# Per-head hand-over of the q/k high and low parts between ScalarE and VectorE, with a reslotted last q group, group-norm averages and final attention chunk

A Trainium2 kernel in raw Bass, reviewed for correctness before it was run.

## The reference

~~~python
import numpy as np
import jax
import jax.numpy as jnp
def _softmax(x, axis=-1):
    return jax.nn.softmax(x, axis=axis)
def _gelu(x):
    return jax.nn.gelu(x, approximate=True)
def _silu(x):
    return jax.nn.silu(x)
def _sigmoid(x):
    return jax.nn.sigmoid(x)
def _layernorm(x, axis=-1, eps=1e-5):
    m = jnp.mean(x, axis=axis, keepdims=True)
    v = jnp.var(x, axis=axis, keepdims=True)
    return (x - m) / jnp.sqrt(v + eps)
def _scatter_add(tgt, idx, src, axis=0):
    return tgt.at[idx].add(src)
def _segment_sum(src, seg, n):
    return jax.ops.segment_sum(src, seg, n)
kernel_name = 'mk_conv_seq_d1_conv_nchw512_12d9b1'
def setup_inputs(seed: int = 0):
    np.random.seed(seed)
    _w = jnp.asarray
    def _rec_inputs():
        import jax
        import jax.numpy as jnp
        _gk = jax.random.key(seed)
        x = 7.22e-05 + 1 * jax.random.normal(jax.random.fold_in(_gk, 1), (16, 512, 32, 32), jnp.float32)
        return x
    x = _rec_inputs()
    def _L0_conv_setup():
        import jax, jax.numpy as jnp
        import numpy as np
        NUM_GROUPS = 32
        NUM_HEADS = 8
        EPS = 1e-05
        def _group_norm(x, w, b):
            B, C, L = x.shape
            g = NUM_GROUPS
            xg = x.reshape(B, g, C // g, L)
            mean = jnp.mean(xg, axis=(2, 3), keepdims=True)
            var = jnp.var(xg, axis=(2, 3), keepdims=True)
            xn = ((xg - mean) * jax.lax.rsqrt(var + EPS)).reshape(B, C, L)
            return xn * w[None, :, None] + b[None, :, None]
        key = jax.random.key(seed)
        ks = jax.random.split(key, 4)
        b, c, h, w = (16, 512, 32, 32)
        x = jax.random.normal(ks[0], (b, c, h, w), dtype=jnp.float32)
        gn_w = jnp.ones((c,), dtype=jnp.float32)
        gn_b = jnp.zeros((c,), dtype=jnp.float32)
        qkv_w = jax.random.normal(ks[1], (3 * c, c), dtype=jnp.float32) * (1.0 / np.sqrt(c))
        qkv_b = jnp.zeros((3 * c,), dtype=jnp.float32)
        proj_w = jax.random.normal(ks[2], (c, c), dtype=jnp.float32) * (1.0 / np.sqrt(c))
        proj_b = jnp.zeros((c,), dtype=jnp.float32)
        return {'x': x, 'gn_w': gn_w, 'gn_b': gn_b, 'qkv_w': qkv_w, 'qkv_b': qkv_b, 'proj_w': proj_w, 'proj_b': proj_b}
    _L0_conv_all = _L0_conv_setup()
    _L0_conv_in = {k: v for k, v in _L0_conv_all.items() if k in ('gn_w', 'gn_b', 'qkv_w', 'qkv_b', 'proj_w', 'proj_b', )}
    del _L0_conv_all
    return {
        "x": x,
        "L0_conv_gn_w": _L0_conv_in["gn_w"],
        "L0_conv_gn_b": _L0_conv_in["gn_b"],
        "L0_conv_qkv_w": _L0_conv_in["qkv_w"],
        "L0_conv_qkv_b": _L0_conv_in["qkv_b"],
        "L0_conv_proj_w": _L0_conv_in["proj_w"],
        "L0_conv_proj_b": _L0_conv_in["proj_b"],
    }
def reference(x, L0_conv_gn_w, L0_conv_gn_b, L0_conv_qkv_w, L0_conv_qkv_b, L0_conv_proj_w, L0_conv_proj_b):
    import jax
    import jax.numpy as jnp
    def _L0_conv_ref(x, gn_w, gn_b, qkv_w, qkv_b, proj_w, proj_b):
        import jax, jax.numpy as jnp
        import numpy as np
        NUM_GROUPS = 32
        NUM_HEADS = 8
        EPS = 1e-05
        def _group_norm(x, w, b):
            B, C, L = x.shape
            g = NUM_GROUPS
            xg = x.reshape(B, g, C // g, L)
            mean = jnp.mean(xg, axis=(2, 3), keepdims=True)
            var = jnp.var(xg, axis=(2, 3), keepdims=True)
            xn = ((xg - mean) * jax.lax.rsqrt(var + EPS)).reshape(B, C, L)
            return xn * w[None, :, None] + b[None, :, None]
        b, c, h, w = x.shape
        L = h * w
        xr = x.reshape(b, c, L)
        xn = _group_norm(xr, gn_w, gn_b)
        qkv = jnp.einsum('oc,bcl->bol', qkv_w, xn) + qkv_b[None, :, None]
        q, k, v = jnp.split(qkv, 3, axis=1)
        H = NUM_HEADS
        ch = c // H
        bs = b * H
        q = q.reshape(bs, ch, L)
        k = k.reshape(bs, ch, L)
        v = v.reshape(bs, ch, L)
        scale = 1.0 / np.sqrt(np.sqrt(ch))
        weight = jnp.einsum('bct,bcs->bts', q * scale, k * scale)
        weight = jax.nn.softmax(weight.astype(jnp.float32), axis=-1).astype(weight.dtype)
        a = jnp.einsum('bts,bcs->bct', weight, v)
        a = a.reshape(b, c, L)
        a = jnp.einsum('oc,bcl->bol', proj_w, a) + proj_b[None, :, None]
        return (xr + a).reshape(b, c, h, w)
    def _gn(v, G=32, eps=1e-5):
        B_, C_, H_, W_ = v.shape
        g = v.reshape(B_, G, C_ // G, H_, W_)
        m = jnp.mean(g, axis=(2, 3, 4), keepdims=True)
        s = jnp.var(g, axis=(2, 3, 4), keepdims=True)
        return ((g - m) / jnp.sqrt(s + eps)).reshape(v.shape)
    def _ln_c(v, eps=1e-6):
        m = jnp.mean(v, axis=1, keepdims=True)
        s = jnp.var(v, axis=1, keepdims=True)
        return (v - m) / jnp.sqrt(s + eps)
    def _ln_t(v, eps=1e-5):
        m = jnp.mean(v, axis=-1, keepdims=True)
        s = jnp.var(v, axis=-1, keepdims=True)
        return (v - m) / jnp.sqrt(s + eps)
    def _to_tokens(v):
        B_, C_, H_, W_ = v.shape
        return v.reshape(B_, C_, H_ * W_).transpose(0, 2, 1)
    def _from_tokens(t, like):
        B_, C_, H_, W_ = like.shape
        return t.transpose(0, 2, 1).reshape(B_, C_, H_, W_)
    x = _L0_conv_ref(x, L0_conv_gn_w, L0_conv_gn_b, L0_conv_qkv_w, L0_conv_qkv_b, L0_conv_proj_w, L0_conv_proj_b)
    return x
_drawn_inputs = setup_inputs
def setup_inputs(seed=0):
    import zlib
    import numpy as np
    out = dict(_drawn_inputs(seed))
    spreads = {'L0_conv_gn_w': (1.0, 0.6),
     'L0_conv_gn_b': (0.0, 0.1),
     'L0_conv_qkv_b': (0.0, 0.1),
     'L0_conv_proj_b': (0.0, 0.1)}
    factors = {}
    for name, (base, spread) in spreads.items():
        noise = np.random.default_rng([zlib.crc32(name.encode()), seed]).standard_normal(out[name].shape)
        drawn = base * np.exp(spread * noise) if base else spread * noise
        out[name] = jnp.asarray(drawn.astype(out[name].dtype))
    for name, factor in factors.items():
        out[name] = (out[name] * factor).astype(out[name].dtype)
    return out
~~~

## The kernel before

This version passed the check below.

~~~python
from contextlib import ExitStack
import concourse.bass as bass
import concourse.mybir as mybir
F32 = mybir.dt.float32
F32R = mybir.dt.float32r
ALU = mybir.AluOpType
ACT = mybir.ActivationFunctionType
AX = mybir.AxisListType
P = 128
B, C, L = 16, 512, 1024
HEADS, GROUPS = 8, 32
CH = C // HEADS
CT = C // P
PAIRS = HEADS // 2
ST = L // P
HALF = 512
TC = L // HALF
ITEMS = 2 * ST
CHUNKS = ITEMS // 4
CQ = L // CHUNKS
EPS = 1e-5
QUARTERS = 4
QSCALE = 1.0 / CH ** 0.5
ACC_PROLOGUE = 2 + ST + 3
ACC_STEP = CHUNKS + 2 * TC
PROJ_GROUPS = CT * TC
ACC_TURN = 2 + ST + PROJ_GROUPS
STAT_LINKS = 10
def build(nc, x, w_qkv_t, w_proj_t, b_qkv, b_v_row, b_proj, gn_w, gn_b, ident_in, group_in, out):
    ctx = ExitStack()
    with ctx:
        def sb(name, shape, dt=F32):
            return ctx.enter_context(nc.sbuf_tensor(name, shape, dt))
        def ps(name, shape):
            return ctx.enter_context(nc.psum_tensor(name, shape, F32))
        def sem(name):
            return ctx.enter_context(nc.semaphore(name))
        w_v = sb("w_v", [P, 2, CT, C], F32R)
        w_o = sb("w_o", [P, CT, C])
        w_qk = sb("w_qk", [P, 2, CT, 2, P], F32R)
        x_img = sb("x_img", [P, CT * L])
        xn = sb("xn", [P, 2, CT, L], F32R)
        q_stack = sb("q_stack", [P, 2, L], F32R)
        k_stack = sb("k_stack", [P, 2, 2, L], F32R)
        v_img = sb("v_img", [P, ST, C])
        v_pair = sb("v_pair", [P, ST, P])
        probs = sb("probs", [P, 2, L])
        probs_t = sb("probs_t", [P, 2, 2, ST, CQ])
        attn = sb("attn", [P, PAIRS * L])
        resid = sb("resid", [P, 2, HALF])
        done = sb("done", [P, 2, HALF])
        bias_qkv = sb("bias_qkv", [P, 3 * CT])
        bias_qk = sb("bias_qk", [P, 2, PAIRS])
        bias_pair = sb("bias_pair", [P, 2])
        bias_v = sb("bias_v", [P, C])
        bias_o = sb("bias_o", [P, CT])
        gamma = sb("gamma", [P, CT])
        beta = sb("beta", [P, CT])
        ident = sb("ident", [P, P])
        group = sb("group", [P, P])
        neg_max = sb("neg_max", [P, ITEMS])
        row_sum = sb("row_sum", [P, ITEMS])
        row_inv = sb("row_inv", [P, ITEMS])
        bn = sb("bn", [P, CT * 2 * 6])
        sum_means = sb("sum_means", [P, CT])
        dist = sb("dist", [P, CT * QUARTERS])
        dist_sq = sb("dist_sq", [P, CT * QUARTERS])
        mean_g = sb("mean_g", [P, CT])
        spread = sb("spread", [P, CT])
        var_g = sb("var_g", [P, CT])
        root = sb("root", [P, CT])
        rstd = sb("rstd", [P, CT])
        newton = sb("newton", [P, CT])
        scale_c = sb("scale_c", [P, CT])
        shift_c = sb("shift_c", [P, CT])
        scores = ps("scores", [P, 2, L])
        turned = ps("turned", [P, 2, 4, P])
        acc = ps("acc", [P, 2, HALF])
        w_qk_dram = nc.dram_tensor("w_qk_dram", [PAIRS, P, 2, CT, 2, P], F32R, kind="Internal").ap()
        consts_loaded = sem("consts_loaded")
        group_loaded = sem("group_loaded")
        w_v_loaded = sem("w_v_loaded")
        w_qk_raw_loaded = sem("w_qk_raw_loaded")
        w_hi_ready = sem("w_hi_ready")
        w_lo_ready = sem("w_lo_ready")
        w_stored = sem("w_stored")
        bias_ready = sem("bias_ready")
        pair_bias_ready = sem("pair_bias_ready")
        w_qk_loaded = sem("w_qk_loaded")
        x_loaded = sem("x_loaded")
        stat_link = sem("stat_link")
        root_ready = sem("root_ready")
        affine_step = sem("affine_step")
        affine_ready = sem("affine_ready")
        xn_hi_ready = sem("xn_hi_ready")
        xn_full_ready = sem("xn_full_ready")
        xn_ready = sem("xn_ready")
        acc_filled = sem("acc_filled")
        acc_free = sem("acc_free")
        qk_hi_ready = sem("qk_hi_ready")
        v_pair_loaded = sem("v_pair_loaded")
        scores_ready = sem("scores_ready")
        max_ready = sem("max_ready")
        exp_done = sem("exp_done")
        inv_ready = sem("inv_ready")
        probs_ready = sem("probs_ready")
        transposed = sem("transposed")
        probs_t_ready = sem("probs_t_ready")
        resid_loaded = [sem(f"resid_loaded_{n}") for n in range(2)]
        done_free = [sem(f"done_free_{n}") for n in range(2)]
        QK_GROUPS = [(1, 0), (1, 1), (0, 0), (0, 1)]
        def acc_base(b, j):
            return (b * PAIRS + j) * ACC_STEP + b * ACC_TURN + ACC_PROLOGUE
        def bank(use):
            return (ACC_PROLOGUE + use) % 2
        USE_LAST_QK = 0
        USE_AVERAGE = 1
        def use_chunk(kind, c):
            return 1 + (2 if kind == "turn" else 0) + c + (3 if kind != "end" and c == CHUNKS - 1 else 0)
        def use_qk(kind, i):
            return use_chunk(kind, CHUNKS - 2) + 1 + i
        def use_v(st):
            return ACC_STEP + 2 + st
        def use_out(kind, n):
            return (ACC_STEP + 2 + ST if kind == "turn" else 1 + CHUNKS) + n
        def half(tc):
            return slice(tc * HALF, (tc + 1) * HALF)
        def tile_of(c):
            return x_img[:, c * L:(c + 1) * L]
        w_raw = probs_t[:].rearrange("p a h s q -> p (a h s q)")[:, 0:CT * 3 * C].rearrange("p (c o) -> p c o", c=CT)
        q_parts = k_stack[:].rearrange("p h s (c l) -> p (h s c l)", l=C).rearrange("p (s c o) -> p s c o", s=2, c=CT)
        split_parts = ((q_parts[:, 0], q_parts[:, 1]),
                       (q_stack[:].rearrange("p h l -> p (h l)").rearrange("p (c o) -> p c o", c=CT),
                        w_qk[:].rearrange("p s c g o -> p (s c g o)").rearrange("p (c o) -> p c o", c=CT)))
        block = ctx.enter_context(nc.Block())
        def load_image(sp, b):
            sp.dma_start(x_img[:].rearrange("p (c l) -> p c l", c=CT),
                         x[b].rearrange("(c p) l -> p c l", p=P)).then_inc(x_loaded, 16)
        def load_w_qk(sp, j):
            sp.dma_start(w_qk[:].bitcast(F32).rearrange("p s c g o -> p (s c g o)"),
                         w_qk_dram[j].bitcast(F32).rearrange("p s c g o -> p (s c g o)")).then_inc(w_qk_loaded, 16)
        def sync_step(sp, b, j, kind):
            g = b * PAIRS + j
            base = acc_base(b, j)
            sp.wait_ge(acc_free, base)
            sp.dma_start(v_pair[:], v_img[:, :, bass.ds(j * P, P)]).then_inc(v_pair_loaded, 16)
            if kind != "end":
                sp.wait_ge(acc_free, base + (USE_LAST_QK + 1))
                load_w_qk(sp, j + 1 if kind == "middle" else 0)
            if kind == "middle":
                return
            for n in range(PROJ_GROUPS + 1):
                if n < PROJ_GROUPS:
                    if n >= 2:
                        sp.wait_ge(acc_free, base + (use_out(kind, n - 2) + 1))
                    ot, tc = divmod(n, TC)
                    sp.dma_start(resid[:, n % 2, :], x[b, ot * P:(ot + 1) * P, half(tc)])\
                      .then_inc(resid_loaded[n % 2], 16)
                if n:
                    sp.wait_ge(acc_free, base + (use_out(kind, n - 1) + 1))
                    ot, tc = divmod(n - 1, TC)
                    sp.dma_start(out[b, ot * P:(ot + 1) * P, half(tc)], done[:, (n - 1) % 2, :])\
                      .then_inc(done_free[(n - 1) % 2], 16)
        @block.sync
        def _(sp):
            for n in range(2):
                sp.sem_inc(done_free[n], 16)
            for dst, src in ((group, group_in), (gamma, gn_w), (beta, gn_b)):
                sp.dma_start(dst[:], src).then_inc(group_loaded, 16)
            load_image(sp, 0)
            w_rows = w_qkv_t.rearrange("(c p) o -> p c o", p=P)
            sp.dma_start(w_raw[:, :, 2 * C:3 * C], w_rows[:, :, 2 * C:3 * C]).then_inc(w_v_loaded, 16)
            sp.dma_start(w_raw[:, :, 0:2 * C], w_rows[:, :, 0:2 * C]).then_inc(w_qk_raw_loaded, 16)
            for dst, src in ((bias_qkv, b_qkv), (bias_v, b_v_row), (bias_o, b_proj), (ident, ident_in)):
                sp.dma_start(dst[:], src).then_inc(consts_loaded, 16)
            sp.dma_start(w_o[:], w_proj_t.rearrange("(c p) o -> p c o", p=P)).then_inc(consts_loaded, 16)
            sp.wait_ge(w_lo_ready, 3)
            for which in range(2):
                for part in range(2):
                    for j in range(PAIRS):
                        sp.dma_start(w_qk_dram[j, :, part, :, which, :].bitcast(F32),
                                     split_parts[which][part].bitcast(F32)[:, :, j * P:(j + 1) * P])\
                          .then_inc(w_stored, 16)
            sp.wait_ge(w_stored, 16 * 4 * PAIRS)
            load_w_qk(sp, 0)
            with sp.Fori(0, B - 1) as b:
                sp.wait_ge(xn_ready, (b + 1) * CT)
                load_image(sp, b + 1)
                with sp.Fori(0, PAIRS - 1) as j:
                    sync_step(sp, b, j, "middle")
                sync_step(sp, b, PAIRS - 1, "turn")
            with sp.Fori(0, PAIRS - 1) as j:
                sync_step(sp, B - 1, j, "middle")
            sync_step(sp, B - 1, PAIRS - 1, "end")
            for n in range(2):
                sp.wait_ge(done_free[n], 16 * (B * PROJ_GROUPS // 2 + 1))
        def split_lo(pool, b):
            for c in range(CT):
                pool.wait_ge(xn_full_ready, b * CT + (c + 1))
                pool.tensor_tensor(xn[:, 1, c, :], tile_of(c), xn[:, 0, c, :].bitcast(F32), ALU.subtract)\
                    .then_inc(xn_ready, 1)
        @block.gpsimd
        def _(pool):
            split_lo(pool, 0)
            with pool.Fori(1, B) as b:
                split_lo(pool, b)
        def group_root(act, b, use):
            act.wait_ge(acc_free, use + 1)
            nc.scalar.activation(root[:], var_g[:], ACT.Sqrt).then_inc(root_ready, 1)
        def normalise(act, b, c):
            act.wait_ge(xn_hi_ready, b * CT + (c + 1))
            nc.scalar.activation(tile_of(c), tile_of(c), ACT.Identity,
                                 bias=shift_c[:, c:c + 1], scale=scale_c[:, c:c + 1]).then_inc(xn_full_ready, 1)
        def qk_hi(act, n, i, use, slot):
            which, tc = QK_GROUPS[i]
            act.wait_ge(acc_filled, use + 1)
            if i == 0:
                act.wait_ge(pair_bias_ready, n + 1)
            for h in range(2):
                rows = slice(h * CH, (h + 1) * CH)
                for to in ((slice(0, CH), slice(CH, P)) if which else (rows,)):
                    stack = k_stack[to, h, 0, half(tc)] if which else q_stack[to, h, half(tc)]
                    last = nc.scalar.activation(stack, acc[rows, slot, :], ACT.Identity,
                                                bias=bias_pair[rows, which:which + 1])
            last.then_inc(qk_hi_ready, 1)
        def softmax_exp(act, g, i, first=False):
            act.wait_ge(max_ready, g * ITEMS + (i + 1))
            if not first:
                act.wait_ge(transposed, g * 2 * ITEMS + (2 * (i - 1) if i >= 2 else 0))
            nc.scalar.activation(probs[:, i % 2, :], scores[:, i % 2, :], ACT.Exp, bias=neg_max[:, i:i + 1],
                                 accum_out=row_sum[:, i:i + 1]).then_inc(exp_done, 1)
        def copy_turned(act, b, j, kind, i):
            g = b * PAIRS + j
            c, h, t = i // 4, i % 2, i // 2 % 2
            if i == 0:
                act.wait_ge(acc_filled, acc_base(b, j))
            elif i % 4 == 0 and c >= 2:
                act.wait_ge(acc_filled, acc_base(b, j) + (use_chunk(kind, c - 2) + 1))
            for k in range(2):
                act.wait_ge(transposed, g * 2 * ITEMS + (2 * i + k + 1))
                nc.scalar.activation(probs_t[:, c % 2, h, 4 * k:4 * k + 4, t * P:(t + 1) * P], turned[:, k, :, :],
                                     ACT.Copy).then_inc(probs_t_ready, 1)
        def scalar_step(act, b, j, kind):
            g = b * PAIRS + j
            base = acc_base(b, j)
            for i in range(ITEMS - 2):
                copy_turned(act, b, j, kind, i)
                softmax_exp(act, g, i + 2)
                if i == (1 if kind == "turn" else 3):
                    qk_hi(act, g, 3, base + USE_LAST_QK, bank(USE_LAST_QK))
                if kind == "turn" and i == 3:
                    group_root(act, b + 1, base + (USE_AVERAGE + 1))
                if kind == "turn" and i in (6, 8, 10, 12):
                    normalise(act, b + 1, i // 2 - 3)
            for i in range(2):
                if kind != "end":
                    qk_hi(act, g + 1, i, base + use_qk(kind, i), bank(use_qk(kind, i)))
                copy_turned(act, b, j, kind, ITEMS - 2 + i)
            if kind != "end":
                qk_hi(act, g + 1, 2, base + use_qk(kind, 2), bank(use_qk(kind, 2)))
                softmax_exp(act, g + 1, 0)
                softmax_exp(act, g + 1, 1)
        @block.scalar
        def _(act):
            act.wait_ge(w_v_loaded, 16)
            nc.scalar.activation(w_v[:, 0, :, :], w_raw[:, :, 2 * C:3 * C], ACT.Copy).then_inc(w_hi_ready, 1)
            group_root(act, 0, 1)
            for c in range(CT):
                normalise(act, 0, c)
            act.wait_ge(w_qk_raw_loaded, 16)
            for which, scale in enumerate((QSCALE, 1.0)):
                nc.scalar.activation(split_parts[which][0], w_raw[:, :, which * C:(which + 1) * C], ACT.Copy,
                                     scale=scale).then_inc(w_hi_ready, 1)
            act.wait_ge(w_stored, 16 * 4 * PAIRS)
            for i in range(3):
                qk_hi(act, 0, i, 2 + ST + i, i % 2)
            softmax_exp(act, 0, 0, first=True)
            softmax_exp(act, 0, 1, first=True)
            with act.Fori(0, B - 1) as b:
                with act.Fori(0, PAIRS - 1) as j:
                    scalar_step(act, b, j, "middle")
                scalar_step(act, b, PAIRS - 1, "turn")
            with act.Fori(0, PAIRS - 1) as j:
                scalar_step(act, B - 1, j, "middle")
            scalar_step(act, B - 1, PAIRS - 1, "end")
        def channel_stats(dve, c, h):
            return nc.vector.bn_stats(bn[:, bass.ds((c * 2 + h) * 6, 6)], x_img[:, bass.ds(c * L + h * HALF, HALF)])
        def split_lo_weights(dve, which, hi, lo, scale, n):
            dve.wait_ge(w_hi_ready, n)
            nc.vector.scalar_tensor_tensor(lo, w_raw[:, :, which * C:(which + 1) * C], scale, hi.bitcast(F32),
                                           ALU.mult, ALU.subtract).then_inc(w_lo_ready, 1)
        def sum_of_means(dve, b):
            dve.wait_ge(stat_link, b * STAT_LINKS + 1)
            nc.vector.tensor_reduce(sum_means[:], quarter(1).rearrange("p (c q) -> p c q", q=QUARTERS), AX.X, ALU.add)\
              .then_inc(stat_link, 1)
        def quarter(field):
            return bn[:].rearrange("p (q f) -> p q f", f=3)[:, :, field]
        def group_mean(dve, b, use, slot):
            base = b * STAT_LINKS
            dve.wait_ge(acc_filled, use + 1)
            nc.vector.tensor_scalar(mean_g[:], acc[:, slot, 0:CT], 1.0 / QUARTERS, None, ALU.mult).then_inc(acc_free, 1)
            dve.wait_ge(acc_free, use + 1)
            for c in range(CT):
                q = slice(c * QUARTERS, (c + 1) * QUARTERS)
                last = nc.vector.tensor_scalar(dist[:, q], quarter(1)[:, q], mean_g[:, c:c + 1], None, ALU.subtract)
            last.then_inc(stat_link, 1)
            dve.wait_ge(stat_link, base + 3)
            nc.vector.tensor_tensor(dist_sq[:], dist[:], dist[:], ALU.mult).then_inc(stat_link, 1)
            dve.wait_ge(stat_link, base + 4)
            nc.vector.scalar_tensor_tensor(dist[:], quarter(2), 1.0 * QUARTERS / L, dist_sq[:], ALU.mult, ALU.add)\
              .then_inc(stat_link, 1)
            dve.wait_ge(stat_link, base + 5)
            nc.vector.tensor_reduce(spread[:], dist[:].rearrange("p (c q) -> p c q", q=QUARTERS), AX.X, ALU.add)\
              .then_inc(stat_link, 1)
        def group_variance(dve, b, use, slot):
            dve.wait_ge(acc_filled, use + 1)
            nc.vector.tensor_scalar(var_g[:], acc[:, slot, 0:CT], 1.0 / QUARTERS, EPS, ALU.mult, ALU.add).then_inc(acc_free, 1)
        def group_affine(dve, b):
            base = b * STAT_LINKS
            dve.wait_ge(root_ready, b + 1)
            nc.vector.reciprocal(rstd[:], root[:]).then_inc(stat_link, 1)
            dve.wait_ge(stat_link, base + 7)
            nc.vector.tensor_tensor(newton[:], rstd[:], rstd[:], ALU.mult).then_inc(stat_link, 1)
            dve.wait_ge(stat_link, base + 8)
            nc.vector.scalar_tensor_tensor(newton[:], newton[:], -0.5, var_g[:], ALU.mult, ALU.mult)\
              .then_inc(stat_link, 1)
            dve.wait_ge(stat_link, base + 9)
            nc.vector.scalar_tensor_tensor(rstd[:], newton[:], 1.5, rstd[:], ALU.add, ALU.mult).then_inc(stat_link, 1)
            dve.wait_ge(stat_link, base + 10)
            nc.vector.tensor_tensor(scale_c[:], rstd[:], gamma[:], ALU.mult).then_inc(affine_step, 1)
            dve.wait_ge(affine_step, b * 2 + 1)
            nc.vector.tensor_tensor(newton[:], mean_g[:], scale_c[:], ALU.mult).then_inc(affine_step, 1)
            dve.wait_ge(affine_step, b * 2 + 2)
            nc.vector.tensor_tensor(shift_c[:], beta[:], newton[:], ALU.subtract).then_inc(affine_ready, 1)
        def normalise_hi(dve, b, c):
            dve.wait_ge(affine_ready, b + 1)
            nc.vector.tensor_scalar(xn[:, 0, c, :], tile_of(c), scale_c[:, c:c + 1], shift_c[:, c:c + 1],
                                    ALU.mult, ALU.add).then_inc(xn_hi_ready, 1)
        def v_out(dve, b, st, use, slot, first=False):
            dve.wait_ge(acc_filled, use + 1)
            if st == 0 and not first:
                dve.wait_ge(v_pair_loaded, b * PAIRS * 16)
            nc.vector.tensor_tensor(v_img[:, st, :], acc[:, slot, :], bias_v[:], ALU.add).then_inc(acc_free, 1)
        def pair_bias(dve, j):
            nc.vector.tensor_scalar(bias_pair[:].rearrange("p (k o) -> p k o", o=1), bias_qk[:, :, bass.ds(j, 1)], 1.0,
                                    None, ALU.mult).then_inc(pair_bias_ready, 1)
        def qk_lo(dve, n, i, slot):
            which, tc = QK_GROUPS[i]
            dve.wait_ge(qk_hi_ready, n * 4 + (i + 1))
            for h in range(2):
                rows, others = slice(h * CH, (h + 1) * CH), slice((1 - h) * CH, (2 - h) * CH)
                for to in ((slice(0, CH), slice(CH, P)) if which else (others,)):
                    stack = k_stack[to, h, 1, half(tc)] if which else q_stack[to, h, half(tc)]
                    hi = k_stack[rows, h, 0, half(tc)] if which else q_stack[rows, h, half(tc)]
                    last = nc.vector.scalar_tensor_tensor(stack, acc[rows, slot, :], bias_pair[rows, which:which + 1],
                                                          hi.bitcast(F32), ALU.add, ALU.subtract)
            last.then_inc(acc_free, 1)
        def row_max(dve, g, i):
            dve.wait_ge(scores_ready, g * ITEMS + (i + 1))
            nc.vector.tensor_reduce(neg_max[:, i:i + 1], scores[:, i % 2, :], AX.X, ALU.max, negate=True)\
              .then_inc(max_ready, 1)
        def divide(dve, g, i):
            dve.wait_ge(exp_done, g * ITEMS + (i + 1))
            nc.vector.reciprocal(row_inv[:, i:i + 1], row_sum[:, i:i + 1]).then_inc(inv_ready, 1)
            dve.wait_ge(inv_ready, g * ITEMS + (i + 1))
            nc.vector.tensor_scalar(probs[:, i % 2, :], probs[:, i % 2, :], row_inv[:, i:i + 1], None, ALU.mult)\
              .then_inc(probs_ready, 1)
        def attn_out(dve, j, c, base, use):
            dve.wait_ge(acc_filled, base + (use + 1))
            nc.vector.tensor_copy(attn[:, bass.ds(j * L + c * CQ, CQ)], acc[:, bank(use), 0:CQ]).then_inc(acc_free, 1)
        def proj_out(dve, b, n, base, use):
            ot = n // TC
            dve.wait_ge(acc_filled, base + (use + 1))
            dve.wait_ge(resid_loaded[n % 2], (b * (PROJ_GROUPS // 2) + (n // 2 + 1)) * 16)
            dve.wait_ge(done_free[n % 2], (b * (PROJ_GROUPS // 2) + (n // 2 + 1)) * 16)
            nc.vector.scalar_tensor_tensor(done[:, n % 2, :], acc[:, bank(use), :], bias_o[:, ot:ot + 1],
                                           resid[:, n % 2, :], ALU.add, ALU.add).then_inc(acc_free, 1)
        def vector_step(dve, b, j, kind, stats=True):
            g = b * PAIRS + j
            base = acc_base(b, j)
            if stats:
                dve.wait_ge(x_loaded, (b + 2) * 16)
            for i in range(ITEMS - 2):
                row_max(dve, g, i + 2)
                divide(dve, g, i + 1)
                if i == (1 if kind == "turn" else 3):
                    qk_lo(dve, g, 3, bank(USE_LAST_QK))
                if i == ITEMS // 2 and kind != "end":
                    pair_bias(dve, j + 1 if kind == "middle" else 0)
                if i in (8, 12):
                    attn_out(dve, j, i // 4 - 2, base, use_chunk(kind, i // 4 - 2))
                if stats and i < 2:
                    last = channel_stats(dve, j, i)
                if kind == "turn":
                    if i == 1:
                        last.then_inc(stat_link, 1)
                        sum_of_means(dve, b + 1)
                    elif i == 2:
                        group_mean(dve, b + 1, base + USE_AVERAGE, bank(USE_AVERAGE))
                    elif i == 3:
                        group_variance(dve, b + 1, base + (USE_AVERAGE + 1), bank(USE_AVERAGE + 1))
                    elif i == 4:
                        group_affine(dve, b + 1)
                    elif i == 5:
                        dve.wait_ge(acc_filled, base + (USE_LAST_QK + 1))
                        normalise_hi(dve, b + 1, 0)
                    elif i in (7, 9, 11):
                        normalise_hi(dve, b + 1, (i - 5) // 2)
            divide(dve, g, ITEMS - 1)
            attn_out(dve, j, 2, base, use_chunk(kind, 2))
            if kind != "end":
                dve.wait_ge(pair_bias_ready, g + 2)
                for i in range(3):
                    qk_lo(dve, g + 1, i, bank(use_qk(kind, i)))
                row_max(dve, g + 1, 0)
                row_max(dve, g + 1, 1)
                divide(dve, g + 1, 0)
            attn_out(dve, j, CHUNKS - 1, base, use_chunk(kind, CHUNKS - 1))
            if kind == "turn":
                for st in range(ST):
                    v_out(dve, b + 1, st, base + use_v(st), bank(use_v(st)))
            if kind != "middle":
                for n in range(PROJ_GROUPS):
                    proj_out(dve, b, n, base, use_out(kind, n))
        @block.vector
        def _(dve):
            dve.wait_ge(x_loaded, 16)
            for n in range(2 * CT):
                last = channel_stats(dve, n // 2, n % 2)
            last.then_inc(stat_link, 1)
            sum_of_means(dve, 0)
            group_mean(dve, 0, 0, 0)
            group_variance(dve, 0, 1, 1)
            split_lo_weights(dve, 2, w_v[:, 0, :, :], w_v[:, 1, :, :], 1.0, 1)
            dve.wait_ge(group_loaded, 48)
            group_affine(dve, 0)
            for c in range(CT):
                normalise_hi(dve, 0, c)
            for which, scale in enumerate((QSCALE, 1.0)):
                split_lo_weights(dve, which, *split_parts[which], scale, 2 + which)
            dve.wait_ge(consts_loaded, 16 * 5)
            nc.vector.tensor_scalar(bias_qk[:, 0, :], bias_qkv[:, 0:CT], QSCALE, None, ALU.mult).then_inc(bias_ready, 1)
            nc.vector.tensor_copy(bias_qk[:, 1, :], bias_qkv[:, CT:2 * CT]).then_inc(bias_ready, 1)
            dve.wait_ge(bias_ready, 2)
            pair_bias(dve, 0)
            for st in range(ST):
                v_out(dve, 0, st, 2 + st, st % 2, first=True)
            dve.wait_ge(pair_bias_ready, 1)
            for i in range(3):
                qk_lo(dve, 0, i, i % 2)
            row_max(dve, 0, 0)
            row_max(dve, 0, 1)
            divide(dve, 0, 0)
            with dve.Fori(0, B - 1) as b:
                with dve.Fori(0, PAIRS - 1) as j:
                    vector_step(dve, b, j, "middle")
                vector_step(dve, b, PAIRS - 1, "turn")
            with dve.Fori(0, PAIRS - 1) as j:
                vector_step(dve, B - 1, j, "middle", stats=False)
            vector_step(dve, B - 1, PAIRS - 1, "end", stats=False)
        def bank_free(pe, use, first=False):
            if not first:
                pe.wait_ge(acc_free, use - 1)
        def group_average(pe, b, which, use, slot, first=False):
            pe.wait_ge(stat_link, b * STAT_LINKS + (2, 6)[which])
            bank_free(pe, use, first)
            src = (sum_means, spread)[which][:]
            nc.tensor.matmul(acc[:, slot, 0:CT], group[:], src, start=True, stop=True).then_inc(acc_filled, 1)
        def split_product(terms, out_ap, part=slice(None)):
            for n in range(len(terms))[part]:
                last = nc.tensor.matmul(out_ap, *terms[n], start=n == 0, stop=n == len(terms) - 1)
            return last
        def project_v(pe, st, use, slot):
            px = slice(st * P, (st + 1) * P)
            bank_free(pe, use)
            split_product([(xn[:, a, c, px], w_v[:, w, c, :]) for c in range(CT) for a, w in ((0, 0), (0, 1), (1, 0))],
                          acc[:, slot, :]).then_inc(acc_filled, 1)
        def project_qk(pe, i, use, slot, part=0, parts=1):
            which, tc = QK_GROUPS[i]
            if part == 0:
                bank_free(pe, use)
            terms = [(w_qk[:, w, c, which, :], xn[:, a, c, half(tc)])
                     for c in range(CT) for w, a in ((0, 0), (0, 1), (1, 0))]
            n = len(terms) // parts
            last = split_product(terms, acc[:, slot, :], slice(part * n, (part + 1) * n))
            if part == parts - 1:
                last.then_inc(acc_filled, 1)
        def score(pe, g, i, written=None, first=False):
            t, h = divmod(i, 2)
            if written is not None:
                pe.wait_ge(acc_free, written)
            if not first:
                pe.wait_ge(exp_done, g * ITEMS + (i - 1))
            lhs = q_stack[:, h, t * P:(t + 1) * P]
            for tc in range(TC):
                nc.tensor.matmul(scores[:, i % 2, half(tc)], lhs, k_stack[:, h, 0, half(tc)], start=True, stop=False)
                last = nc.tensor.matmul(scores[:, i % 2, half(tc)], lhs, k_stack[:, h, 1, half(tc)],
                                        start=False, stop=True)
            last.then_inc(scores_ready, 1)
        def transpose(pe, g, i):
            pe.wait_ge(probs_ready, g * ITEMS + (i + 1))
            for k in range(2):
                if i:
                    pe.wait_ge(probs_t_ready, g * 2 * ITEMS + (2 * i - 1 + k))
                for n in range(4):
                    s = (4 * k + n) * P
                    last = nc.tensor.transpose(turned[:, k, n, :], probs[:, i % 2, s:s + P], ident[:])
                last.then_inc(transposed, 1)
        def attend(pe, g, c, quarters, use, slot):
            if 0 in quarters:
                pe.wait_ge(probs_t_ready, g * 2 * ITEMS + 8 * (c + 1))
                if c == 0:
                    pe.wait_ge(v_pair_loaded, (g + 1) * 16)
                bank_free(pe, use)
            for st in range(quarters[0] * ST // 4, (quarters[-1] + 1) * ST // 4):
                for h in range(2):
                    rows = slice(h * CH, (h + 1) * CH)
                    last = nc.tensor.matmul(acc[rows, slot, 0:CQ], v_pair[:, st, rows], probs_t[:, c % 2, h, st, :],
                                            start=st == 0, stop=st == ST - 1)
            if 3 in quarters:
                last.then_inc(acc_filled, 1)
        def project_out(pe, n, use, slot, chunks_done=None):
            ot, tc = divmod(n, TC)
            bank_free(pe, use)
            if n == 0:
                pe.wait_ge(acc_free, chunks_done)
            for c in range(CT):
                last = nc.tensor.matmul(acc[:, slot, :], w_o[:, c, ot * P:(ot + 1) * P],
                                        attn[:, c * L + tc * HALF:c * L + (tc + 1) * HALF],
                                        start=c == 0, stop=c == CT - 1)
            last.then_inc(acc_filled, 1)
        def tensor_step(pe, b, j, kind):
            g = b * PAIRS + j
            base = acc_base(b, j)
            spread_chunks = {4 * c + 4 + q: (c, [q]) for c in range(2) for q in range(4)}
            spread_chunks.update({12: (2, [0, 1]), 13: (2, [2, 3])})
            for i in range(ITEMS - 2):
                score(pe, g, i + 2, base + (USE_LAST_QK + 1) if i + 2 == ITEMS // 2 else None)
                parts = 2 if kind == "turn" else 4
                if i < parts:
                    project_qk(pe, 3, base + USE_LAST_QK, bank(USE_LAST_QK), i, parts)
                transpose(pe, g, i)
                if i in spread_chunks:
                    c, quarters = spread_chunks[i]
                    attend(pe, g, c, quarters, base + use_chunk(kind, c), bank(use_chunk(kind, c)))
                if kind == "turn" and i in (2, 3):
                    use = USE_AVERAGE + i - 2
                    group_average(pe, b + 1, i - 2, base + use, bank(use))
            last_chunk = use_chunk(kind, CHUNKS - 1)
            if kind == "end":
                transpose(pe, g, ITEMS - 2)
                transpose(pe, g, ITEMS - 1)
                attend(pe, g, CHUNKS - 1, [0, 1, 2, 3], base + last_chunk, bank(last_chunk))
            else:
                pe.wait_ge(w_qk_loaded, (g + 2) * 16)
                if kind == "turn":
                    pe.wait_ge(xn_ready, (b + 2) * CT)
                for i in range(3):
                    project_qk(pe, i, base + use_qk(kind, i), bank(use_qk(kind, i)))
                    if i < 2:
                        transpose(pe, g, ITEMS - 2 + i)
                attend(pe, g, CHUNKS - 1, [0, 1, 2], base + last_chunk, bank(last_chunk))
                score(pe, g + 1, 0, base + (use_qk(kind, 2) + 1))
                score(pe, g + 1, 1)
                attend(pe, g, CHUNKS - 1, [3], base + last_chunk, bank(last_chunk))
            if kind == "turn":
                for st in range(ST):
                    project_v(pe, st, base + use_v(st), bank(use_v(st)))
            if kind != "middle":
                for n in range(PROJ_GROUPS):
                    use = use_out(kind, n)
                    project_out(pe, n, base + use, bank(use), base + (last_chunk + 1))
        @block.tensor
        def _(pe):
            pe.wait_ge(group_loaded, 48)
            group_average(pe, 0, 0, 0, 0, first=True)
            group_average(pe, 0, 1, 1, 1, first=True)
            pe.wait_ge(w_lo_ready, 1)
            pe.wait_ge(xn_ready, CT)
            for st in range(ST):
                project_v(pe, st, 2 + st, st % 2)
            pe.wait_ge(w_qk_loaded, 16)
            pe.wait_ge(consts_loaded, 16 * 5)
            for i in range(3):
                project_qk(pe, i, 2 + ST + i, i % 2)
            score(pe, 0, 0, ACC_PROLOGUE, first=True)
            score(pe, 0, 1, first=True)
            with pe.Fori(0, B - 1) as b:
                with pe.Fori(0, PAIRS - 1) as j:
                    tensor_step(pe, b, j, "middle")
                tensor_step(pe, b, PAIRS - 1, "turn")
            with pe.Fori(0, PAIRS - 1) as j:
                tensor_step(pe, B - 1, j, "middle")
            tensor_step(pe, B - 1, PAIRS - 1, "end")
    return nc
def kernel(x, L0_conv_gn_w, L0_conv_gn_b, L0_conv_qkv_w, L0_conv_qkv_b, L0_conv_proj_w, L0_conv_proj_b):
    import numpy as np
    import concourse.bacc as bacc
    from concourse.bass_utils import run_bass_kernel_spmd
    def columns(a):
        return np.ascontiguousarray(np.asarray(a).reshape(-1, P).T)
    same_group = np.arange(P)[:, None] // (C // GROUPS) == np.arange(P)[None, :] // (C // GROUPS)
    arrays = {
        "x": np.ascontiguousarray(np.asarray(x).reshape(B, C, L)),
        "w_qkv_t": np.ascontiguousarray(np.asarray(L0_conv_qkv_w).T),
        "w_proj_t": np.ascontiguousarray(np.asarray(L0_conv_proj_w).T),
        "b_qkv": columns(L0_conv_qkv_b),
        "b_v_row": np.ascontiguousarray(np.broadcast_to(np.asarray(L0_conv_qkv_b)[None, 2 * C:], (P, C))),
        "b_proj": columns(L0_conv_proj_b),
        "gn_w": columns(L0_conv_gn_w),
        "gn_b": columns(L0_conv_gn_b),
        "identity": np.eye(P, dtype=np.float32),
        "group_mean": same_group.astype(np.float32) / np.float32(C // GROUPS),
    }
    nc = bacc.Bacc("TRN2", target_bir_lowering=False, num_devices=1)
    args = [nc.dram_tensor(n, a.shape, F32, kind="ExternalInput").ap() for n, a in arrays.items()]
    out = nc.dram_tensor("out", (B, C, L), F32, kind="ExternalOutput").ap()
    build(nc, *args, out)
    result = run_bass_kernel_spmd(nc, [arrays], core_ids=[0])
    return result.results[0]["out"].reshape(B, C, 32, 32)
~~~

## The change

The change hands each q/k projection from ScalarE (high part) to VectorE (low part) one head at a time, so VectorE can start on head 0 while ScalarE still evacuates head 1. For the last q group the two heads are spread over two consecutive item slots, so neither engine takes a long detour inside one softmax slot. The next image's group-norm averages, variance, root and affine move one slot later to keep the accumulator uses in order. Half of the last attention chunk, instead of a quarter, is now held back to fill TensorE after the next pair's first scores.

~~~diff
--- before.py
+++ after.py
@@ -210,20 +210,21 @@
         def normalise(act, b, c):
             act.wait_ge(xn_hi_ready, b * CT + (c + 1))
             nc.scalar.activation(tile_of(c), tile_of(c), ACT.Identity,
                                  bias=shift_c[:, c:c + 1], scale=scale_c[:, c:c + 1]).then_inc(xn_full_ready, 1)
-        def qk_hi(act, n, i, use, slot):
+        def qk_hi(act, n, i, use, slot, heads=(0, 1)):
             which, tc = QK_GROUPS[i]
-            act.wait_ge(acc_filled, use + 1)
+            if 0 in heads:
+                act.wait_ge(acc_filled, use + 1)
             if i == 0:
                 act.wait_ge(pair_bias_ready, n + 1)
-            for h in range(2):
+            for h in heads:
                 rows = slice(h * CH, (h + 1) * CH)
                 for to in ((slice(0, CH), slice(CH, P)) if which else (rows,)):
                     stack = k_stack[to, h, 0, half(tc)] if which else q_stack[to, h, half(tc)]
                     last = nc.scalar.activation(stack, acc[rows, slot, :], ACT.Identity,
                                                 bias=bias_pair[rows, which:which + 1])
-            last.then_inc(qk_hi_ready, 1)
+                last.then_inc(qk_hi_ready, 1)
         def softmax_exp(act, g, i, first=False):
             act.wait_ge(max_ready, g * ITEMS + (i + 1))
             if not first:
                 act.wait_ge(transposed, g * 2 * ITEMS + (2 * (i - 1) if i >= 2 else 0))
@@ -242,14 +243,15 @@
                                      ACT.Copy).then_inc(probs_t_ready, 1)
         def scalar_step(act, b, j, kind):
             g = b * PAIRS + j
             base = acc_base(b, j)
+            last_qk_slots = (1, 2) if kind == "turn" else (3, 4)
             for i in range(ITEMS - 2):
                 copy_turned(act, b, j, kind, i)
                 softmax_exp(act, g, i + 2)
-                if i == (1 if kind == "turn" else 3):
-                    qk_hi(act, g, 3, base + USE_LAST_QK, bank(USE_LAST_QK))
-                if kind == "turn" and i == 3:
+                if i in last_qk_slots:
+                    qk_hi(act, g, 3, base + USE_LAST_QK, bank(USE_LAST_QK), (i - last_qk_slots[0],))
+                if kind == "turn" and i == 4:
                     group_root(act, b + 1, base + (USE_AVERAGE + 1))
                 if kind == "turn" and i in (6, 8, 10, 12):
                     normalise(act, b + 1, i // 2 - 3)
             for i in range(2):
@@ -343,19 +345,20 @@
             nc.vector.tensor_tensor(v_img[:, st, :], acc[:, slot, :], bias_v[:], ALU.add).then_inc(acc_free, 1)
         def pair_bias(dve, j):
             nc.vector.tensor_scalar(bias_pair[:].rearrange("p (k o) -> p k o", o=1), bias_qk[:, :, bass.ds(j, 1)], 1.0,
                                     None, ALU.mult).then_inc(pair_bias_ready, 1)
-        def qk_lo(dve, n, i, slot):
+        def qk_lo(dve, n, i, slot, heads=(0, 1)):
             which, tc = QK_GROUPS[i]
-            dve.wait_ge(qk_hi_ready, n * 4 + (i + 1))
-            for h in range(2):
+            for h in heads:
+                dve.wait_ge(qk_hi_ready, n * 8 + (2 * i + h + 1))
                 rows, others = slice(h * CH, (h + 1) * CH), slice((1 - h) * CH, (2 - h) * CH)
                 for to in ((slice(0, CH), slice(CH, P)) if which else (others,)):
                     stack = k_stack[to, h, 1, half(tc)] if which else q_stack[to, h, half(tc)]
                     hi = k_stack[rows, h, 0, half(tc)] if which else q_stack[rows, h, half(tc)]
                     last = nc.vector.scalar_tensor_tensor(stack, acc[rows, slot, :], bias_pair[rows, which:which + 1],
                                                           hi.bitcast(F32), ALU.add, ALU.subtract)
-            last.then_inc(acc_free, 1)
+            if 1 in heads:
+                last.then_inc(acc_free, 1)
         def row_max(dve, g, i):
             dve.wait_ge(scores_ready, g * ITEMS + (i + 1))
             nc.vector.tensor_reduce(neg_max[:, i:i + 1], scores[:, i % 2, :], AX.X, ALU.max, negate=True)\
               .then_inc(max_ready, 1)
@@ -379,13 +382,14 @@
             g = b * PAIRS + j
             base = acc_base(b, j)
             if stats:
                 dve.wait_ge(x_loaded, (b + 2) * 16)
+            last_qk_slots = (2, 3) if kind == "turn" else (4, 5)
             for i in range(ITEMS - 2):
                 row_max(dve, g, i + 2)
                 divide(dve, g, i + 1)
-                if i == (1 if kind == "turn" else 3):
-                    qk_lo(dve, g, 3, bank(USE_LAST_QK))
+                if i in last_qk_slots:
+                    qk_lo(dve, g, 3, bank(USE_LAST_QK), (i - last_qk_slots[0],))
                 if i == ITEMS // 2 and kind != "end":
                     pair_bias(dve, j + 1 if kind == "middle" else 0)
                 if i in (8, 12):
                     attn_out(dve, j, i // 4 - 2, base, use_chunk(kind, i // 4 - 2))
@@ -394,15 +398,14 @@
                 if kind == "turn":
                     if i == 1:
                         last.then_inc(stat_link, 1)
                         sum_of_means(dve, b + 1)
-                    elif i == 2:
+                    elif i == 3:
                         group_mean(dve, b + 1, base + USE_AVERAGE, bank(USE_AVERAGE))
-                    elif i == 3:
+                    elif i == 4:
                         group_variance(dve, b + 1, base + (USE_AVERAGE + 1), bank(USE_AVERAGE + 1))
-                    elif i == 4:
+                    elif i == 5:
                         group_affine(dve, b + 1)
-                    elif i == 5:
                         dve.wait_ge(acc_filled, base + (USE_LAST_QK + 1))
                         normalise_hi(dve, b + 1, 0)
                     elif i in (7, 9, 11):
                         normalise_hi(dve, b + 1, (i - 5) // 2)
@@ -542,11 +545,11 @@
                 transpose(pe, g, i)
                 if i in spread_chunks:
                     c, quarters = spread_chunks[i]
                     attend(pe, g, c, quarters, base + use_chunk(kind, c), bank(use_chunk(kind, c)))
-                if kind == "turn" and i in (2, 3):
-                    use = USE_AVERAGE + i - 2
-                    group_average(pe, b + 1, i - 2, base + use, bank(use))
+                if kind == "turn" and i in (3, 4):
+                    use = USE_AVERAGE + i - 3
+                    group_average(pe, b + 1, i - 3, base + use, bank(use))
             last_chunk = use_chunk(kind, CHUNKS - 1)
             if kind == "end":
                 transpose(pe, g, ITEMS - 2)
                 transpose(pe, g, ITEMS - 1)
@@ -558,12 +561,12 @@
                 for i in range(3):
                     project_qk(pe, i, base + use_qk(kind, i), bank(use_qk(kind, i)))
                     if i < 2:
                         transpose(pe, g, ITEMS - 2 + i)
-                attend(pe, g, CHUNKS - 1, [0, 1, 2], base + last_chunk, bank(last_chunk))
+                attend(pe, g, CHUNKS - 1, [0, 1], base + last_chunk, bank(last_chunk))
                 score(pe, g + 1, 0, base + (use_qk(kind, 2) + 1))
                 score(pe, g + 1, 1)
-                attend(pe, g, CHUNKS - 1, [3], base + last_chunk, bank(last_chunk))
+                attend(pe, g, CHUNKS - 1, [2, 3], base + last_chunk, bank(last_chunk))
             if kind == "turn":
                 for st in range(ST):
                     project_v(pe, st, base + use_v(st), bank(use_v(st)))
             if kind != "middle":
~~~

## The check

The check is the build for the chip, then a run in the instruction-level simulator with its race detector on. The run must end, and the outputs must be finite and agree with the reference within bounds. The ways it can end:

A. it passes
B. a data race: two accesses to the same memory (SBUF, PSUM or DRAM) that nothing orders, a PSUM bank conflict among them
C. a semaphore race: a wait that different increments can meet, or an increment or clear that is not ordered with a wait and can change what the wait sees
D. deadlock or hang: instructions wait on each other for ever, whether the build finds the cycle, the simulator stops, or the run times out
E. NaN or inf turns up in an output or on the way
F. wrong values: finite, but they differ from the reference by more than the check allows
G. a read of memory that was never written or still holds another tile's data, or an access out of bounds
H. the build refuses the kernel: no space, an operand or instruction that the hardware rules do not allow, or a check of the builder such as low-precision accumulation
I. the chip stops the program with an error

## The review, before the run

**Riskiest place: one `acc` bank read by two engines.** Before, VectorE touched the bank only after both heads of `qk_hi` had finished. Now `last.then_inc(qk_hi_ready, 1)` sits inside the head loop. VectorE can read `acc[0:64, slot, :]` while ScalarE reads `acc[64:128, slot, :]`, and nothing orders the two.
- Both accesses are reads, and they cover quadrants 0–1 and 2–3. The Trainium skill's "PSUM — Partial Sum Buffer" says engines collide per bank and 32-partition quadrant, and that different quadrants of one bank run clean.
- It is safe by that rule. A detector that ignored partitions would object, so this place deserves the least trust.

**SBUF during that overlap.** ScalarE head 1 writes `k_stack[to, 1, 0, ...]` or `q_stack[64:128, 1, ...]`. VectorE head 0 reads and writes only head index 0. These are disjoint.

**`qk_hi_ready` counts.** Each pair now gives 4 groups × 2 heads = 8 increments, all from ScalarE in program order. The wait is `n * 8 + (2 * i + h + 1)`. Pair 0 asks for 1..6 in the prologue and 7, 8 in its step; pair 1 starts at 9. Group 3 of pair g precedes group 0 of pair g+1 on both engines.

**`acc_free`.** The increment is guarded by `if 1 in heads`, so there is still one per group. It follows both per-head waits, so it covers ScalarE's reads as well. Head 1 of `qk_hi` omits the `acc_filled` wait, but ScalarE already made that wait for head 0.

**Last q group, middle and end.** TensorE fills use 0 in slot 3. ScalarE runs in slots 3 and 4, VectorE in 4 and 5. `score` for item 8 waits for `base + 1` in TensorE slot 6. VectorE slot 5 needs only item 7's score, issued in TensorE slot 5, so there is no cycle. Chunk 0 (use 1) needs only `acc_free >= base`.

**Turn, uses 0 to 3.**
- Use 0 is filled in TensorE slot 1 and freed in VectorE slot 3.
- Average 0 (use 1) is issued in TensorE slot 3. `group_mean` follows `qk_lo` head 1 in VectorE slot 3, so its own wait for `base + 2` is met.
- In TensorE slot 4, `attend` chunk 0 quarter 0 (use 3) now precedes average 1 (use 2). Use 3 shares a bank with use 1 and waits for `base + 2`, which `group_mean` gives. Use 2 is in the other bank and waits for `base + 1`, so it cannot clear the open attention group's written bits.
- `acc_filled` still rises in use order: average 1 increments in slot 4, chunk 0 only in slot 7. `group_variance` therefore waits for the right `base + 3`.

**Turn, deadlock.** Average 1 sits behind `attend`, which needs ScalarE's `copy_turned` of item 3 in slot 3. `group_root` is in ScalarE slot 4, after `softmax_exp` of item 6. `group_affine` in VectorE slot 5 needs that root, and `divide` of item 6 needs that exp; both are already issued. `normalise` at ScalarE slot 6 follows `normalise_hi` at VectorE slot 5. No cycle was found.

**`stat_link`.** It still takes ten increments per image in the same order, so the waits at 2 and 6 hold.

**Buffer reuse.**
- `bias_pair` is rewritten in VectorE slot 8, after both `qk_hi_ready` waits of the last group.
- `w_qk` reloads after `base + 1`, hence after the last projection.
- `xn` is rewritten after `acc_filled >= base + 1`, which is kept.

**Final chunk.** `[0, 1]` covers st 0–3 and `[2, 3]` covers st 4–7, with one start, one stop and one increment. The scores between them use other banks. Their waits depend on `qk_lo`, not on the held-back half. `probs_t` is rewritten only after `acc_filled` reaches the next base.

**Numerics, shapes and instruction forms** are unchanged: the same operations on the same slices.

Chances: A 79%, B 14%, C 2%, D 2%, E 0.5%, F 1%, G 0.5%, H 0.5%, I 0.5%.

Forecast: A

## The result

The version passed the check.

## An earlier try

An earlier version of this change deadlocked:

~~~text
DeadlockException: Deadlock detected!
simulate(): machine quiescent with 10 timeline(s) still parked — deadlock:
  core 0 I-167: parked on SemWait { wait: SyncWait { sync_type: semaphore, id: 119, ant_name: Some("acc_free"), wait_mode: sem_ge_reg, wait_value: None, wait_reg: Some("SP_tmp_164") }, receive_overhead_ns: 0 }
  core 0 I-1763: parked on SemWait { wait: SyncWait { sync_type: semaphore, id: 119, ant_name: Some("acc_free"), wait_mode: sem_ge_reg, wait_value: None, wait_reg: Some("DVE_tmp_1758") }, receive_overhead_ns: 7 }
  core 0 I-1764: parked on DeviceAcquire { device: Engine { engine: DVE, component: WAIT_STAGE }, role: OTHER, parts: DeviceParts { mask: 65535, mode: 0 } }
  core 0 I-1765: parked on DeviceAcquire { device: Engine { engine: DVE, component: WAIT_STAGE }, role: OTHER, parts: DeviceParts { mask: 65535, mode: 0 } }
  core 0 I-1766: parked on DeviceAcquire { device: Engine { engine: DVE, component: WAIT_STAGE }, role: OTHER, parts: DeviceParts { mask: 65535, mode: 0 } }
  core 0 I-1768: parked on DeviceAcquire { device: Engine { engine: DVE, component: WAIT_STAGE }, role: OTHER, parts: DeviceParts { mask: 65535, mode: 0 } }
[cut]
~~~

From that version to this one:

~~~diff
--- before.py
+++ after.py
@@ -250,7 +250,7 @@
                 softmax_exp(act, g, i + 2)
                 if i in last_qk_slots:
                     qk_hi(act, g, 3, base + USE_LAST_QK, bank(USE_LAST_QK), (i - last_qk_slots[0],))
-                if kind == "turn" and i == 3:
+                if kind == "turn" and i == 4:
                     group_root(act, b + 1, base + (USE_AVERAGE + 1))
                 if kind == "turn" and i in (6, 8, 10, 12):
                     normalise(act, b + 1, i // 2 - 3)
@@ -399,13 +399,12 @@
                     if i == 1:
                         last.then_inc(stat_link, 1)
                         sum_of_means(dve, b + 1)
-                    elif i == 2:
+                    elif i == 3:
                         group_mean(dve, b + 1, base + USE_AVERAGE, bank(USE_AVERAGE))
-                    elif i == 3:
+                    elif i == 4:
                         group_variance(dve, b + 1, base + (USE_AVERAGE + 1), bank(USE_AVERAGE + 1))
-                    elif i == 4:
+                    elif i == 5:
                         group_affine(dve, b + 1)
-                    elif i == 5:
                         dve.wait_ge(acc_filled, base + (USE_LAST_QK + 1))
                         normalise_hi(dve, b + 1, 0)
                     elif i in (7, 9, 11):
@@ -547,9 +546,9 @@
                 if i in spread_chunks:
                     c, quarters = spread_chunks[i]
                     attend(pe, g, c, quarters, base + use_chunk(kind, c), bank(use_chunk(kind, c)))
-                if kind == "turn" and i in (2, 3):
-                    use = USE_AVERAGE + i - 2
-                    group_average(pe, b + 1, i - 2, base + use, bank(use))
+                if kind == "turn" and i in (3, 4):
+                    use = USE_AVERAGE + i - 3
+                    group_average(pe, b + 1, i - 3, base + use, bank(use))
             last_chunk = use_chunk(kind, CHUNKS - 1)
             if kind == "end":
                 transpose(pe, g, ITEMS - 2)
~~~

## Why

**The run.** The check passed. The earlier try decides the riskiest ordering point, because it differs from this version only in where the group-norm average sequence sits.

**`group_mean` against `qk_lo` in the turn step.** In both versions VectorE's `last_qk_slots` for a turn are (2, 3). With `if 1 in heads:`, use 0 of `acc` is counted free only in slot 3. `group_mean` increments `acc_free` itself and then executes `dve.wait_ge(acc_free, use + 1)`, with use = base + 1, so it needs base + 2.
- Earlier try: the order on VectorE was `qk_lo` head 0 and `group_mean` in slot 2, then `qk_lo` head 1 in slot 3. In slot 2 the count could reach only base + 1, from `group_mean`'s own increment. The missing increment stood later in the same in-order stream, so VectorE waited for itself.
- The tool text fits. A DVE instruction is parked on `acc_free` with its value in a register, and other DVE instructions are parked on the engine's `WAIT_STAGE`. `group_mean` holds the only VectorE wait on `acc_free` in the code. The tool does not name the holder; code order does.
- This version: `qk_lo` head 1 comes first within slot 3 and gives base + 1. `group_mean` follows and gives base + 2, so its wait is met.

The order also matters to waits that read `acc_free` as "uses freed in order". In the earlier try the first increment after base came from use 1, before VectorE had read head 1 of use 0. The waits for `base + (USE_LAST_QK + 1)`, on TensorE before item 8's score and on SyncE before the weight load, would have accepted it.

**Average 1 after the first quarter of chunk 0.** In TensorE slot 4, `attend` opens use 3 before average 1 takes use 2. `ACC_PROLOGUE` is 13, so uses 1 and 3 are in bank 0 and uses 0 and 2 in bank 1. Use 3 waits for base + 2, which `group_mean` gives after reading bank 0. Average 1's `start=True` falls in the other bank and leaves the open group alone. `acc_filled` still rises in use order, since chunk 0 increments only in slot 7.

**`qk_hi_ready`.** Four groups of two heads give 8 increments per pair, and the wait is `n * 8 + (2 * i + h + 1)`. Keeping `n * 4` would have let pair 1 start at 5, a value pair 0 already supplies, so VectorE could have subtracted a high part not yet rewritten (not run). Likewise, an unguarded `last.then_inc(acc_free, 1)` would have counted the split group twice (not run).

**One bank, two readers.** ScalarE can read `acc[64:128, slot, :]` while VectorE reads `acc[0:64, slot, :]`. Both are reads, in different quadrants, and their SBUF targets differ in head index.

**Final chunk.** `[0, 1]` and `[2, 3]` still cover eight `st` values with one start and one stop per head and one increment. The scores between them write a different PSUM tensor.

**Not settled.** The pass does not show whether the two reads ever overlapped, or by which rule the detector accepted them. Nor was it run with only `group_mean` moved, so the need for each of the other moves is not shown separately. The TensorE and ScalarE moves put the averages and the root in the slots where VectorE now takes the mean and the variance.

## On a chip

The pass leaves open whether ScalarE and VectorE reading one `acc` bank at the same time is clean on silicon. The Trainium skill's "PSUM — Partial Sum Buffer" reports such pairs clean on different 32-partition quadrants, with an error and mostly wrong data on the same one, and the code's split at partition 64 falls on a quadrant edge. No chip run of this kernel is shown.

## The review in hindsight

The forecast was right. The deciding step was the line "`group_mean` follows `qk_lo` head 1 in VectorE slot 3, so its own wait for `base + 2` is met". That is the order the earlier try lacked, and the review counted it instead of assuming it. The bank and count order for uses 2 and 3 in TensorE slot 4 was also worked out with numbers.

The ranking could have been sharper. The review gave the least trust to the shared `acc` bank and 14% to B; the 2% for deadlock was sound once the order had been checked. The same-engine order of `qk_lo` head 1 before `group_mean` got a single line, although a move of one slot there stops the kernel. The wait directly after `group_mean`'s own increment, with a target one above what that increment alone can give, marked it as the tighter place.

## What to carry to other kernels

When a piece of work is split over several loop slots and only its last part signals, list every wait on that semaphore by the same engine whose count needs that signal, and check that the signal precedes it in that engine's code. An in-order engine never gets past a wait whose count cannot be reached without its own later increment. Where one semaphore counts uses in a fixed order, keep the increment of every later use behind that of the delayed one, or waits may accept a count that came from the wrong use. When a signal becomes finer, rescale both the per-trip stride and the offset in its waits.
